# A change to a kernel

A Trainium2 kernel in raw Bass. Each change is traced through the code before it is run; then its result is given, and at the end why.

## The inputs

The reference program's inputs, by name, type and shape:

~~~text
x: float32 [6250, 256]
src: int32 [206250]
dst: int32 [206250]
edge_attr_16: float32 [206250, 16]
edge_attr_4: float32 [206250, 4]
edge_weight: float32 [206250]
L0_gnn_W_self: float32 [256, 256]
L0_gnn_W_neighbor: float32 [256, 256]
L0_gnn_bias: float32 [256]
L1_gnn_W_up0: float32 [64, 64]
L1_gnn_W_up1: float32 [64, 64]
L1_gnn_M1: float32 [16, 64]
L1_gnn_M2: float32 [64, 64]
L1_gnn_M3: float32 [64, 64]
L1_gnn_M4: float32 [64, 256]
L1_gnn_W_lin0: float32 [64, 64]
L1_gnn_W_lin1: float32 [64, 64]
L1_gnn_Wsc0: float32 [64, 64]
L1_gnn_Wsc1: float32 [64, 64]
L1_gnn_Wc0: float32 [64, 5]
L1_gnn_Wc1: float32 [64, 4]
L1_gnn_WB0: float32 [64, 64]
L1_gnn_WB1: float32 [64, 64]
L1_gnn_gamma0: float32 [64]
L1_gnn_beta0: float32 [64]
L1_gnn_gamma1: float32 [64]
~~~

## The kernel

This version passes the check below. Parts that the changes do not touch are left out, as marked.

~~~python
from contextlib import ExitStack
import concourse.bass as bass
from concourse import mybir
F32 = mybir.dt.float32
I32 = mybir.dt.int32
BF16 = mybir.dt.bfloat16
ALU = mybir.AluOpType
ACT = mybir.ActivationFunctionType
AX_X = mybir.AxisListType.X
ds = bass.ds
P = 128
N = 6250
E = 206250
D = 256
C = 64
R = 16
EPS = 1e-5
G = 4
SC = P * G
NU = -(-E // (2 * SC))
NSC = 2 * NU
EPAD = NU * 2 * SC
ETAIL = E - (NU - 1) * 2 * SC
ROUNDS = NU // 2
SROWS = NSC // 4
WU = 128
W = 32
GC = 32
GE = GC * P
DW = 7
WG = 136
HB = -(-N // P)
CW = HB * DW
U = 18
NPER = 9
VU = U + GE // (2 * SC)
OFF = NPER * GE // (2 * SC)
LEFT = NU - NPER * VU
R1 = (NPER * U + LEFT) // 2
DC = NPER * GC
DROWS = OFF // 2
TR = 125
NTR = N // TR
BUILDS = (2, 3, 2, 3, 2, 3, 2, 3, 2, 3, 2, 3, 2, 0, 0, 0, 0, 0)
STEPS = (2, 1, 2, 1, 2, 1, 2, 1, 2, 1, 2, 1, 1, 1, 0, 1, 0, 1)
# ... lines 46 to 50 left out
T = 50
# ... lines 52 to 56 left out
HN = H * P
NT = T - 1
PAIRS = (2, 4, 4, 4, 4, 4, 2, 1)
BN = 320
# ... lines 61 to 68 left out
HALF = -(-N // WU)
PASSES = (2 * HALF, -(-N // W))
def bc(ap, axis, n):
    ap = ap.unsqueeze(axis)
# ... lines 73 to 79 stand in the diff
    x2_tab = nc.dram_tensor("x2_tab", [NPAD, D], F32).ap()
# ... lines 81 to 105 stand in the diff
        return tab[ds(t * P, n * P), :].rearrange("(t p) d -> p t d", p=P)
    with ExitStack() as ctx:
        def sb(name, shape, dt=F32):
            return ctx.enter_context(nc.sbuf_tensor(name, shape, dt))
        def sem(name):
            return ctx.enter_context(nc.semaphore(name))
        acc = sb("acc", [P, 4, NPAD])
        work = sb("work", [P, T * D + 2560])
        mlp = sb("mlp", [P, 2560])
        ident = sb("ident", [P, P])
        ones = sb("ones", [P, P])
        win = sb("win", [P, W])
        ws_sb = sb("ws_sb", [P, 2, D])
        wn_sb = sb("wn_sb", [P, 2, D])
        bias_sb = sb("bias_sb", [P, D])
        edge_sb = sb("edge_sb", [P, 1664])
        m1_sb = sb("m1_sb", [P, 4, P])
        m2_sb = sb("m2_sb", [P, P])
        m3_sb = sb("m3_sb", [P, P])
# ... lines 125 to 148 left out
        ps = ctx.enter_context(nc.psum_tensor("ps", [P, 8, 512], F32))
        X = acc[:, 2:4, :].rearrange("p q n -> p (q n)").rearrange("p (t d) -> p t d", d=D)
        s_zx = sem("s_zx")
        s_zw = sem("s_zw")
# ... lines 153 to 159 stand in the diff
        s_sq = sem("s_sq")
        s_lnt = sem("s_lnt")
# ... lines 162 to 167 left out
        s_chk = sem("s_chk")
        s_chk_ps = sem("s_chk_ps")
# ... lines 170 to 183 stand in the diff
        wts2 = [(wn_sb[:, :, :], w_nb.rearrange("(k p) n -> p k n", p=P))]
        m4v = m4.rearrange("h (b c) -> h b c", b=4)
        for lo in range(2):
            r = slice(lo * C, (lo + 1) * C)
            wts += [(m2_sb[r, r], m2), (m3_sb[r, r], m3)]
# ... lines 189 to 208 left out
        with nc.Block() as block:
            @block.sync
            def _(sp):
# ... lines 212 to 221 left out
                full = (SROWS - 1) * 4 * SC
# ... lines 223 to 227 left out
                for i in (q, q + 1):
                    sp.dma_start(chk_i[SROWS - 1:SROWS, i, 0:r], dst[E - r:E].unsqueeze(0)).then_inc(s_chk_in, 16)
                    sp.dma_start(chk_i[SROWS - 1:SROWS, i, r:SC], dst[E - (SC - r):E].unsqueeze(0)).then_inc(s_chk_in, 16)
                with nc.allow_non_contiguous_dma(reason="one number in 512"):
                    sp.dma_start(base0_i[:, 0:NSC - 1], dst[0:(NSC - 2) * SC + 1:SC].unsqueeze(0)).then_inc(s_chk_in, 16)
                    sp.dma_start(cb_i, dst[0:(DC - 1) * P + 1:P].unsqueeze(0)).then_inc(s_chk_in, 16)
                sp.dma_start(base0_i[:, NSC - 1:NSC], dst[E0:E0 + 1].unsqueeze(0)).then_inc(s_chk_in, 16)
                for c in range(NCH):
# ... lines 236 to 253 stand in the diff
                nc.gpsimd.memset(ident[:, :], 0.0).then_inc(s_id, 1)
                nc.gpsimd.memset(ones[:, :], 1.0).then_inc(s_id, 1)
                pool.wait_ge(s_id, 3)
                nc.gpsimd.affine_select(out=ident[:, :], in_=ident[:, :], compare_op=ALU.not_equal, fill=1.0, base=0,
# ... lines 258 to 263 left out
                for to, of in wts2:
                    pool.dma_start(to, of).then_inc(s_wts2, 16)
                nc.gpsimd.memset(acc[:, 0:2, :], 0.0).then_inc(s_acc0, 1)
# ... lines 267 to 278 stand in the diff
                    nc.scalar.activation(rstd[:, t0:t0 + TC], lnt[:, 5, :], ACT.Sqrt, bias=eps_sb[:, 0:1],
                                         scale=1.0 / D).then_inc(s_sq, 1)
                    act.wait_ge(s_nb, c + 1)
                    with act.Fori(0, 2) as i:
                        for m in range(TC // 2):
                            t = i * (TC // 2) + (t0 + m)
                            nc.scalar.activation(row(h_st[:, ds(t, 1), :]), row(X[:, ds(t, 1), :]), ACT.Relu,
                                                 bias=nbias[:, ds(t, 1)], scale=rstd[:, ds(t, 1)]).then_inc(s_h, 1)
            @block.vector
            def _(dve):
                count = [0]
                def step(ins):
                    count[0] += 1
                    ins.then_inc(s_v0, 1)
# ... lines 293 to 301 stand in the diff
                    t0 = c * TC
                    dve.wait_ge(s_xin[c], 16 * (1 + (c == NCH - 1 and c * TC < T - 2)))
                    with dve.Fori(0, 2) as i:
                        for m in range(TC // 2):
                            t = i * (TC // 2) + (t0 + m)
                            nc.vector.bn_stats(row(mv[:, ds(t, 1), :]), row(X[:, ds(t, 1), :])).then_inc(s_bn, 1)
# ... lines 308 to 314 left out
                first, high, low, bad = (small[0:SROWS, 4 * k:4 * k + 4] for k in range(4))
# ... lines 316 to 402 left out
        def row_of(tab, u):
            return tab[ds(u, 1), :, :].rearrange("o p n -> (o p) n")
        def passes(eng, layer):
            return eng.value_load(npass[0:1, layer:layer + 1], min_val=1, max_val=PASSES[layer])
        s_turn = sem("s_turn")
        flat23 = acc[:, 2:4, :].rearrange("p q n -> p (q n)")
        tail = work[:, T * D:T * D + 2560]
        A = flat23[:, 0:HB * WG].rearrange("p (h w) -> p h w", w=WG)
# ... lines 411 to 417 stand in the diff
        x1o = mlp[:, 1792:2048]
        hot_u = tail[:, 0:2048].rearrange("p (s k w) -> p s k w", s=2, k=8)
        edge_i = tail[0:3 * GC, 2048:2176].bitcast(I32)
        edge_w = tail[0:3 * GC, 2048:2176]
        edge_d = tail[0:2 * GC, 2176:2304].bitcast(I32)
        edge_f = tail[0:3 * GC, 2304:2432]
        rel_d = tail[0:2 * GC, 2432:2560]
        hot_lo = edge_sb[:, 0:512].bitcast(BF16).rearrange("p (b w n) -> p b w n", b=2, w=4)
# ... lines 426 to 434 stand in the diff
        sums_ps = [ps[:, 6 + s, 0:2 * WU] for s in range(2)]
        tile_ps = ps[:, MISC, 0:D]
# ... lines 437 to 439 left out
        done_sems = []
        edge_scope = ctx.enter_context(ExitStack())
# ... lines 442 to 449 stand in the diff
        hot1 = [edge_sem(f"hot1_{s}") for s in range(2)]
        added1 = [edge_sem(f"added1_{s}") for s in range(2)]
        rel1 = edge_sem("rel1")
        base1 = edge_sem("base1")
# ... lines 454 to 464 stand in the diff
        chunk_hot, chunk_ps, chunk_added = edge_sem("chunk_hot"), edge_sem("chunk_ps"), edge_sem("chunk_added")
        a_read, a_zero, dense_done, dense_added = edge_sem("a_read"), edge_sem("a_zero"), edge_sem("dense_done"), edge_sem("dense_added")
        UP = U // 2
        NG = NPER + 1
        NH = DC + 1
        B_SUM = [sum(BUILDS[:i]) for i in range(U + 1)]
        V_SUM = [sum(STEPS[:i]) for i in range(U + 1)]
# ... lines 472 to 493 stand in the diff
                    sp.dma_start(ht_in[0:TR, :], h_tab[ds(t * TR, TR), :]).then_inc(tile_in, 16)
                def load_group(g, turn):
                    sp.wait_ge(group_f, turn)
                    for r in range(2):
                        sp.dma_start(edge_i[r * GC:(r + 1) * GC, :], edges_of(src, g)).then_inc(group_in, 16)
                    sp.dma_start(edge_w[2 * GC:3 * GC, :], edges_of(weight, g)).then_inc(group_in, 16)
                    sp.dma_start(edge_d[GC:2 * GC, :], edges_of(dst, g)).then_inc(group_in, 16)
                with sp.Fori(0, passes(sp, 0)) as pz:
# ... lines 502 to 512 stand in the diff
                                n = TILED.index(i) + 1
                                load_tile(k * len(TILED) + n, pz * NTR + k * len(TILED) + n)
# ... lines 515 to 523 stand in the diff
                        load_tile(t, pz * NTR + t)
                    sp.sem_inc(settled1, 1)
            @block.gpsimd
            def _(pool):
# ... lines 528 to 534 stand in the diff
                            for g in range(G):
# ... lines 536 to 548 stand in the diff
                    pool.wait_ge(settled1, pz * 4 + 4)
                    pool.sem_inc(s_turn, 1)
                    pool.dma_reset()
                    for s in range(2):
                        for j in range(2):
                            pool.sem_clear(got1[s][j])
                    pool.sem_inc(fresh1, 1)
            @block.scalar
            def _(act):
# ... lines 558 to 560 left out
                def pieces(k, c):
                    act.wait_ge(chunk_lo, pz * NH + k * GC + c + 1)
                    for w in range(3):
                        last = nc.scalar.activation(hot_lo[:, c % 2, w, :], hot_lo[:, c % 2, 3, :], ACT.Copy,
# ... lines 565 to 578 left out
                def third(b, turn, half):
                    act.wait_ge(r3_stored[b], half * 16)
                    act.wait_ge(z3_ready, turn + 1)
                    nc.scalar.activation(r3_1[:, b, :], ps[:, ZA, :], ACT.Silu).then_inc(r3_ready, 1)
                def store_tile(t, turn):
                    act.wait_ge(tile_x1, turn + 1)
                    act.dma_start(x1_tab[ds(t * TR, TR), :], x1o[0:TR, :]).then_inc(x1_stored, 16)
                zero(0, HB)
                with act.Fori(0, passes(act, 0)) as pz:
# ... lines 588 to 603 stand in the diff
                    def steps(k, m):
                        turn = pz * NU + k * VU + (m + 2)
                        first_two(turn, m % 2, turn - 2)
                    def rest(k, m):
                        turn = pz * NU + k * VU + m
                        half = pz * (NU // 2) + k * (VU // 2) + m // 2
# ... lines 610 to 648 left out
                        act.wait_ge(r3_stored[b], pz * (8 * NU) + 8 * NU)
                    act.wait_ge(x1_stored, pz * (16 * NTR) + 16 * NTR)
# ... lines 651 to 683 stand in the diff
                    if j == 0:
                        pe.wait_ge(hot1[s], use + 1)
                        pe.wait_ge(added1[s], use)
                    for g in range(G):
                        q = j * G + g
                        for half in range(2):
                            mm = nc.tensor.matmul(sums_ps[s][:, half * WU:(half + 1) * WU], rows_1[:, s, q, half * P:(half + 1) * P],
                                                  hot_u[:, s, q, :], start=(q == 0 and half == 0), stop=(q == 7 and half == 1))
                    mm.then_inc(summed1[s][j], 1)
                def chunk(k, c):
                    pe.wait_ge(chunk_hot, pz * NH + k * GC + (c + 1))
                    pe.wait_ge(chunk_added, (pz * NPER + k) * GC + c)
                    for w in range(3):
                        mm = nc.tensor.matmul(a_ps, hot_lo[:, c % 2, w, :], hot_col[:, c % 2, 0:CW], start=(w == 0), stop=(w == 2))
                    mm.then_inc(chunk_ps, 1)
                def dense(k, i):
# ... lines 700 to 702 left out
                    for h in range(H_SUM[i], H_SUM[i + 1]):
                        for half in range(2):
                            mm = nc.tensor.matmul(dense_ps[:, half, :], h_st[:, h, half * P:(half + 1) * P], A[:, h, :],
                                                  start=(h == 0 and half == 0), stop=(h == HB - 1 and half == 1))
                    mm.then_inc(a_read, 1)
                    if i == U - 1:
                        pe.sem_inc(dense_done, 1)
                def tile_a(turn):
                    pe.wait_ge(tile_in, turn * 32 + 32)
                    pe.wait_ge(tile_x1, turn)
                    for b in range(2):
                        mm = nc.tensor.transpose(tile_ps[:, b * P:b * P + TR], ht_in[0:TR, b * P:(b + 1) * P], ident[0:TR, 0:TR])
# ... lines 715 to 723 stand in the diff
                    nc.tensor.transpose(cols_ps, edge_f, ident[0:3 * GC, 0:3 * GC]).then_inc(group_tp, 1)
# ... lines 725 to 742 stand in the diff
                            use = pz * R1 + k * UP + i // 2
                            k9 = k * UP + i // 2
# ... lines 745 to 747 left out
                            for j in range(2):
                                m = V_SUM[i] + j
                                if j < STEPS[i]:
                                    step_a(k, m)
                                for _ in range(spot[2 * j]):
                                    chunk(k, c)
                                    c += 1
# ... lines 755 to 762 stand in the diff
                                    tile_a(tile)
                                if j == 0 and HIS[i]:
                                    dense(k, i)
                                if j == 0 and i == S_FROM + 2:
                                    pe.wait_ge(tile_x1, pz * NTR + k * len(TILED) + (len(TILED) + 1))
# ... lines 768 to 773 left out
                    for e in range(LEFT):
                        use, k9 = pz * R1 + (NPER * UP + e // 2), NPER * UP + e // 2
# ... lines 776 to 778 left out
                        elif e == 2:
                            pe.wait_ge(r2_ready, pz * NU + (NU - 1))
                            second(pz * NU + (NU - 1))
                        if e < 2:
                            step_b(NPER, e)
                        else:
                            pe.wait_ge(r3_ready, pz * NU + (NU - LEFT + e))
# ... lines 786 to 792 stand in the diff
                        tile_b(tile)
# ... lines 794 to 811 stand in the diff
                def add(u, use, i, order=None):
                    s = i % 2
                    b = dve.value_load(base_i[0:1, ds(u * 2, 1)], min_val=0, max_val=N - 1)
# ... lines 815 to 818 left out
                    to = acc[:, 0:2, ds(b, WU)]
# ... lines 820 to 826 left out
                def chunk_add(k, c):
# ... lines 828 to 833 left out
                    to = A[:, :, ds(o, DW)]
                    nc.vector.tensor_tensor(to, to, a_ps.rearrange("p (h w) -> p h w", w=DW), ALU.add).then_inc(chunk_added, 1)
                def dense_add(k):
                    b = dve.value_load(gb_i[0:1, ds(k, 1)], min_val=0, max_val=N - 1)
                    dve.wait_ge(dense_done, pz * NPER + k + 1)
# ... lines 839 to 848 stand in the diff
                    mid, n = slice(GC, 2 * GC), turn * 7
                    nc.vector.tensor_scalar(edge_i[0:GC, :], edge_i[0:GC, :], P - 1, None, ALU.bitwise_and).then_inc(group_step, 1)
# ... lines 851 to 879 left out
                def tile_ht_copy(turn):
                    dve.wait_ge(tile_tp, turn + 1)
# ... lines 882 to 890 stand in the diff
                    dve.wait_ge(base1, n)
# ... lines 892 to 896 left out
                with dve.Fori(0, passes(dve, 0)) as pz:
# ... lines 898 to 912 stand in the diff
                            u = start + (k * U + i)
# ... lines 914 to 916 left out
                            use_next = pz * R1 + k * UP + (i + 1) // 2
                            if i >= 1:
                                add(u - 1, pz * R1 + k * UP + (i - 1) // 2, i - 1, pz * NPER + k if i == 1 else None)
                            for j in range(2):
                                for b in range(2):
                                    for _ in range(spot[2 * j + b]):
                                        if c + 1 < GC:
                                            chunk_one(k, c + 1)
# ... lines 925 to 934 stand in the diff
                                    if i == S_FROM + 1:
                                        group_rows(pz * NG + k + 1)
                                    if i == S_FROM + 2:
                                        group_columns(pz * NG + k + 1)
# ... lines 939 to 946 stand in the diff
                        use = pz * R1 + (NPER * UP + e // 2)
                        u = NU - LEFT + e
                        tile = pz * NTR + (NTR - LEFT + e)
# ... lines 950 to 959 stand in the diff
                    dve.wait_ge(added1[1], pz * R1 + R1)
                    n = pz * 5 + 3
                    nc.vector.tensor_scalar(base_f[:, :], base_f[:, :], float(WU), None, ALU.add).then_inc(base1, 1)
# ... lines 963 to 969 left out
        def edge_syms(ph):
            return dict(
# ... lines 972 to 976 left out
                hot=[sem(f"hot{ph}_{s}") for s in range(2)],
# ... lines 978 to 983 left out
        def load_units(sp, S, edge_views, rads, edge_used):
            def load(u, pz, k, s):
                use = pz * ROUNDS + k
                for j in range(2):
                    sp.wait_ge(S["got"][s][j], k * (16 * G))
                sp.dma_start(idx[:, s, :].rearrange("p (j g) -> p j g", g=G), unit_of(src_u, u)).then_inc(S["idx"][s], 16)
                for used in edge_used:
                    sp.wait_ge(used[s], use)
                for to, view in edge_views:
                    sp.dma_start(to[:, s, :].rearrange("p (j g) -> p j g", j=2), unit_of(view, u)).then_inc(S["edge"][s], 16)
                sp.wait_ge(S["rad_used"][s], use)
                for to, of in rads(u, s):
                    sp.dma_start(to, of).then_inc(S["rad"][s], 16)
# ... lines 997 to 1005 left out
        def gather_units(pool, S, table, taken, waiters):
            with pool.Fori(0, passes(pool, 1)) as pz:
                with pool.Fori(0, ROUNDS) as k:
                    for s in range(2):
                        use = pz * ROUNDS + k
                        pool.wait_ge(S["idx"][s], use * 16 + 16)
                        for j in range(2):
                            pool.wait_ge(taken[s][j], use)
                            pool.sem_inc(s_turn, 1)
                            for g in range(G):
                                q = j * G + g
                                pool.indirect_dma_start(
                                    out=rows_g[:, s, q, :], out_offset=None, in_=table,
                                    in_offset=bass.IndirectOffsetOnAxis(ap=idx[:, s, q:q + 1], axis=0),
# ... lines 1020 to 1075 left out
        before = [sum(PAIRS[:c]) for c in range(CHUNKS + 1)]
# ... lines 1077 to 1422 left out
        with nc.Block() as block:
# ... lines 1424 to 1426 left out
                def load(i, m):
                    sp.dma_start(h2s[m], h2v[:, :, ds(i, 1), :].rearrange("p h o d -> p (h o) d")).then_inc(u_h2[m], 16)
# ... lines 1429 to 1532 left out
            def _(dve):
# ... lines 1534 to 1578 left out
                count = [1]
# ... lines 1580 to 1613 left out
                for i, group in enumerate(groups[4:], 4):
                    if not NCH <= i < NCH + POOL:
# ... lines 1616 to 1632 stand in the diff
        args[arg] = nc.dram_tensor("in_" + name, a.shape, mybir.dt.from_np(a.dtype), kind="ExternalInput").ap()
    args["out"] = nc.dram_tensor("out_0", (N, D), F32, kind="ExternalOutput").ap()
    build(nc, **args)
    r = run_bass_kernel_spmd(nc, [arrays], core_ids=[0])
    return r.results[0]["out_0"]
~~~

## The check

Each version is built for the chip and then run in the instruction-level simulator with its race detector on. The run must end, and the outputs must be finite and agree with the reference within bounds. A version can fail by a data race, a semaphore race, a deadlock, NaN or inf, wrong values, a read of memory that it has not written, or a refusal by the build. The simulator fills memory that was never written with NaN and refuses most reads of bytes that still belong to an earlier tile.

## Change 1, to the kernel above

~~~diff
--- before.py
+++ after.py
@@ -73,7 +73,7 @@
     shape = list(ap.shape)
     shape[axis] = n
     return ap.to_broadcast(shape)
-def build(nc, x, src, dst, attr16, attr4, weight, w_self, w_nb, bias, w_up0, w_up1, m1, m2, m3, m4,
+def build(nc, x, src, dst, attr16, attr4, weight, rec, w_self, w_nb, bias, w_up0, w_up1, m1, m2, m3, m4,
           w_lin0, w_lin1, w_sc0, w_sc1, wc0, wc1, w_b0, w_b1, gamma0, beta0, gamma1, out):
     h_tab = nc.dram_tensor("h_tab", [NPAD, D], F32).ap()
     up_tab = nc.dram_tensor("up_tab", [NPAD, D], F32).ap()
@@ -81,25 +81,14 @@
     h2t_tab = nc.dram_tensor("h2t_tab", [P, T * D], F32).ap()
     x1_tab = nc.dram_tensor("x1_tab", [NPAD, D], F32).ap()
     r_tab = nc.dram_tensor("r_tab", [NU, P, 4 * P], F32).ap()
-    src_tail = nc.dram_tensor("src_tail", [2 * SC], I32).ap()
-    dst_tail = nc.dram_tensor("dst_tail", [2 * SC], I32).ap()
-    w_tail = nc.dram_tensor("w_tail", [2 * SC], F32).ap()
-    a4_tail = nc.dram_tensor("a4_tail", [2 * SC, 4], F32).ap()
-    a16_tail = nc.dram_tensor("a16_tail", [2 * SC, R], F32).ap()
-    tails = ((src_tail, src), (dst_tail, dst), (w_tail, weight), (a4_tail, attr4), (a16_tail, attr16))
+    def units(full):
+        if len(full.shape) == 1:
+            return full.rearrange("(u j p g) -> u p j g", j=2, p=P, g=G)
+        return full.rearrange("(u j p g) f -> u p j (g f)", j=2, p=P, g=G)
     E0 = (NU - 1) * 2 * SC
-    def units(full, tail):
-        if len(full.shape) == 1:
-            return (full[0:E0].rearrange("(u j p g) -> u p j g", j=2, p=P, g=G),
-                    tail.rearrange("(j p g) -> p j g", j=2, p=P))
-        return (full[0:E0, :].rearrange("(u j p g) f -> u p j (g f)", j=2, p=P, g=G),
-                tail.rearrange("(j p g) f -> p j (g f)", j=2, p=P))
-    src_u, dst_u, w_u = units(src, src_tail), units(dst, dst_tail), units(weight, w_tail)
-    a4_u, a16_u = units(attr4, a4_tail), units(attr16, a16_tail)
+    src_u, dst_u, a4_u = units(src), units(dst), units(attr4)
     def unit_of(view, u):
-        if isinstance(u, int) and u == NU - 1:
-            return view[1]
-        return view[0][ds(u, 1), :, :, :].rearrange("o p j g -> (o p) j g")
+        return view[ds(u, 1), :, :, :].rearrange("o p j g -> (o p) j g")
     def row(ap):
         return ap.rearrange("p o n -> p (o n)")
     def rows(tab, t, n):
@@ -153,7 +142,6 @@
         s_xin = [sem(f"s_xin{c}") for c in range(NCH)]
         s_wts = sem("s_wts")
         s_wts2 = sem("s_wts2")
-        s_tail = sem("s_tail")
         s_chk_in = sem("s_chk_in")
         s_v0 = sem("s_v0")
         s_ln = sem("s_ln")
@@ -170,14 +158,12 @@
         h_st = work[:, 0:T * D].rearrange("p (t d) -> p t d", d=D)
         chk = mlp[0:SROWS, 0:4 * SC].rearrange("p (q e) -> p q e", q=4)
         chk_i = chk.bitcast(I32)
-        cst = work[:, T * D:T * D + 8 * R]
-        neg = work[:, T * D + 8 * R:T * D + 8 * R + 8].bitcast(I32)
         win_i = work[:, T * D + 256:T * D + 256 + CW].bitcast(I32)
         chk_c = mlp[0:DROWS, 0:4 * SC].rearrange("p (q e) -> p q e", q=4 * SC // P).bitcast(I32)
         cb_i = mlp[0:1, 2048:2048 + DC].bitcast(I32)
         cb_f, off_f = (work[0:1, T * D + 640 + k * DC:T * D + 640 + (k + 1) * DC] for k in range(2))
         zeros = acc[:, 0, 0:(NPAD - N) * D // P]
-        wts = [(ws_sb[:, :, :], w_self.rearrange("(k p) n -> p k n", p=P)), (bias_sb[0:1, :], bias.unsqueeze(0))]
+        wts = [(ws_sb[:, :, :], w_self.rearrange("(k p) n -> p k n", p=P)), (bias_sb[:, :], bias.unsqueeze(0).to_broadcast([P, D]))]
         for g in range(8):
             q, half = g // 2, g % 2
             wts.append((m1_sb[g * R:(g + 1) * R, q, half * C:(half + 1) * C], m1))
@@ -236,18 +222,10 @@
                     for t0 in (c * TC, c * TC + TC // 2):
                         sp.wait_ge(s_h, t0 + TC // 2)
                         sp.dma_start(rows(h_tab, t0, TC // 2), h_st[:, t0:t0 + TC // 2, :]).then_inc(s_hst, 16)
-                    if c == 0:
-                        sp.wait_ge(s_tail, 16 * len(tails))
-                        for tab, of in tails:
-                            if len(tab.shape) == 1:
-                                sp.dma_start(tab[0:ETAIL].unsqueeze(0), of[E0:E].unsqueeze(0)).then_inc(s_tail, 16)
-                            else:
-                                sp.dma_start(tab[0:ETAIL, :], of[E0:E, :]).then_inc(s_tail, 16)
                 sp.wait_ge(s_acc0, 1)
                 sp.dma_start(x1_tab[N:NPAD, :].rearrange("n d -> (n d)").rearrange("(p f) -> p f", p=P), zeros).then_inc(s_wts, 16)
                 sp.wait_ge(s_wts, 16 * len(wts) + 16)
                 sp.wait_ge(s_hst, 32 * NCH)
-                sp.wait_ge(s_tail, 32 * len(tails))
             @block.gpsimd
             def _(pool):
                 nc.gpsimd.iota(win_i, pattern=[[1, CW]], base=0, channel_multiplier=0).then_inc(s_id, 1)
@@ -267,12 +245,6 @@
                 pool.wait_ge(s_wts2, 16 * len(wts2))
             @block.scalar
             def _(act):
-                act.wait_ge(s_zw, 1)
-                for tab, of in tails:
-                    flat = tab if len(tab.shape) == 1 else tab.rearrange("e f -> (e f)")
-                    n = 1 if len(tab.shape) == 1 else tab.shape[1]
-                    fill = neg if tab is dst_tail else cst[:, 0:8].bitcast(I32) if tab is src_tail else cst[:, 0:8 * n]
-                    act.dma_start(flat.rearrange("(p f) -> p f", p=P), fill).then_inc(s_tail, 16)
                 for c in range(NCH):
                     t0 = c * TC
                     act.wait_ge(s_ln, c + 1)
@@ -293,9 +265,9 @@
                     dve.wait_ge(s_v0, count[0])
                 step(nc.vector.memset(X[:, T - 2:T, :], 0.0))
                 dve.sem_inc(s_zx, 1)
-                for to, value in ((m1_sb[:], 0.0), (m2_sb[:], 0.0), (m3_sb[:], 0.0), (bias_sb[:, :], 0.0), (cst, 0.0), (neg, -1)):
-                    nc.vector.memset(to, value).then_inc(s_v0, 1)
-                count[0] += 6
+                for to in (m1_sb[:], m2_sb[:], m3_sb[:]):
+                    nc.vector.memset(to, 0.0).then_inc(s_v0, 1)
+                count[0] += 3
                 step(nc.vector.memset(eps_sb[:, :], EPS))
                 dve.sem_inc(s_zw, 1)
                 for c in range(NCH):
@@ -411,7 +383,6 @@
         rows_1 = flat23[:, 6664:10760].rearrange("p (s k d) -> p s k d", s=2, k=8)
         r3_1 = flat23[:, 10760:11784].rearrange("p (s n) -> p s n", s=2)
         xt_in, ht_in, hT = (flat23[:, 11784 + k * D:11784 + (k + 1) * D] for k in range(3))
-        attr_t = flat23[:, 12552:12680]
         r1 = mlp[:, 0:512]
         r2 = mlp[:, 512:1536].rearrange("p (s n) -> p s n", s=2)
         attr = mlp[:, 1536:1792].rearrange("p (s n) -> p s n", s=2)
@@ -426,9 +397,8 @@
         hot_col = edge_sb[:, 512:856].bitcast(BF16).rearrange("p (b n) -> p b n", b=2)
         first_d = edge_sb[0:2 * GC, 856:857]
         rel_1 = edge_sb[:, 864:872]
-        idx_1 = edge_sb[:, 872:896].bitcast(I32).rearrange("p (s k) -> p s k", s=3)
-        dsti_1 = edge_sb[:, 896:912].bitcast(I32).rearrange("p (s k) -> p s k", s=2)
-        wgt = edge_sb[:, 912:928].rearrange("p (s k) -> p s k", s=2)
+        rec_1 = edge_sb[:, 1120:1192].rearrange("p (s k) -> p s k", s=3)
+        rec_i = rec_1.bitcast(I32)
         cols = edge_sb[:, 928:1088].rearrange("p (a c) -> p a c", a=5)
         w_bf = edge_sb[:, 1088:1120].bitcast(BF16).rearrange("p (a c) -> p a c", a=2)
         ZA, ZB, S2B, AB, MISC, IOTA = 0, 1, 2, 3, 4, 5
@@ -442,8 +412,7 @@
         def edge_sem(name):
             done_sems.append(edge_scope.enter_context(nc.semaphore(name)))
             return done_sems[-1]
-        idx_in = [edge_sem(f"idx_in{n}") for n in range(3)]
-        dst_in = [edge_sem(f"dst_in{s}") for s in range(2)]
+        rec_in = [edge_sem(f"rec_in{n}") for n in range(3)]
         got1 = [[edge_sem(f"got1_{s}{j}") for j in range(2)] for s in range(2)]
         chunk_lo = edge_sem("chunk_lo")
         summed1 = [[edge_sem(f"summed1_{s}{j}") for j in range(2)] for s in range(2)]
@@ -454,11 +423,11 @@
         settled1 = edge_sem("settled1")
         fresh1 = edge_sem("fresh1")
         attr_in = [edge_sem(f"attr_in{b}") for b in range(2)]
-        attr_tp, attr_copied, z1_ready, r1_ready, z2_ready, r2_ready, z3_ready, r3_ready = (
-            edge_sem(n) for n in ("attr_tp", "attr_copied", "z1_ready", "r1_ready", "z2_ready", "r2_ready", "z3_ready", "r3_ready"))
+        z1_ready, r1_ready, z2_ready, r2_ready, z3_ready, r3_ready = (
+            edge_sem(n) for n in ("z1_ready", "r1_ready", "z2_ready", "r2_ready", "z3_ready", "r3_ready"))
         r3_stored = [edge_sem(f"r3_stored{b}") for b in range(2)]
-        tile_in, tile_tp, tile_ht, tile_self, tile_x1, x1_stored = (
-            edge_sem(n) for n in ("tile_in", "tile_tp", "tile_ht", "tile_self", "tile_x1", "x1_stored"))
+        tile_in, tile_tp, tile_ht, tile_self, tile_xb, tile_x1, x1_stored = (
+            edge_sem(n) for n in ("tile_in", "tile_tp", "tile_ht", "tile_self", "tile_xb", "tile_x1", "x1_stored"))
         group_in, group_step, group_f, group_tp, group_cols = (
             edge_sem(n) for n in ("group_in", "group_step", "group_f", "group_tp", "group_cols"))
         column_step = edge_sem("column_step")
@@ -472,22 +441,19 @@
         H_SUM = [sum(HIS[:i]) for i in range(U + 1)]
         def edges_of(tab, g):
             return tab[ds(g * GE, GE)].rearrange("(c e) -> c e", e=P)
-        IDX_USES = [(2 * R1 - n + 2) // 3 for n in range(3)]
+        REC_USES = [(2 * R1 - n + 2) // 3 for n in range(3)]
         with nc.Block() as block:
             @block.sync
             def _(sp):
-                def load_idx(u, k9, i):
-                    for j in range(2):
-                        sp.wait_ge(got1[(i + 1) % 2][j], k9 * (16 * G))
-                    sp.dma_start(idx_1[:, i % 3, :].rearrange("p (j g) -> p j g", g=G), unit_of(src_u, u)).then_inc(idx_in[i % 3], 16)
-                def load(u, use, i):
-                    s = i % 2
-                    sp.wait_ge(hot1[s], use)
-                    sp.dma_start(dsti_1[:, s, :].rearrange("p (j g) -> p j g", g=G), unit_of(dst_u, u)).then_inc(dst_in[s], 16)
-                    sp.dma_start(wgt[:, s, :].rearrange("p (j g) -> p j g", g=G), unit_of(w_u, u)).then_inc(dst_in[s], 16)
+                def load_rec(u, k9, use, i):
+                    if i >= 3:
+                        for j in range(2):
+                            sp.wait_ge(got1[(i + 1) % 2][j], k9 * (16 * G))
+                        sp.wait_ge(hot1[(i + 1) % 2], use)
+                    sp.dma_start(rec_i[:, i % 3, :], row_of(rec, u)).then_inc(rec_in[i % 3], 16)
                 def load_attr(w, b, turn):
-                    sp.wait_ge(attr_tp, turn - 1)
-                    sp.dma_start(attr[:, b, :].rearrange("p (j n) -> p j n", j=2), unit_of(a16_u, w)).then_inc(attr_in[b], 16)
+                    sp.wait_ge(z1_ready, turn - 1)
+                    sp.dma_start(attr[:, b, :], row_of(attr16, w)).then_inc(attr_in[b], 16)
                 def load_tile(t, turn):
                     sp.wait_ge(tile_x1, turn)
                     sp.dma_start(xt_in[0:TR, :], x[ds(t * TR, TR), :]).then_inc(tile_in, 16)
@@ -502,11 +468,12 @@
                     sp.wait_ge(fresh1, pz)
                     sp.sem_inc(s_turn, 1)
                     start = sp.value_load(start_i[0:1, 0:1], min_val=0, max_val=OFF)
-                    sp.dma_start(idx_1[:, 0, :].rearrange("p (j g) -> p j g", g=G), unit_of(src_u, start)).then_inc(idx_in[0], 16)
+                    for i in range(3):
+                        load_rec(start + i, 0, 0, i)
                     with sp.Fori(0, NPER) as k:
                         for i in range(U):
-                            load_idx(start + (k * U + (i + 1)), k * UP + i // 2, i + 1)
-                            load(start + (k * U + i), pz * R1 + k * UP + i // 2, i)
+                            done = k * UP + i // 2 + 1
+                            load_rec(start + (k * U + (i + 3)), done, pz * R1 + done, i + 3)
                             for m in range(V_SUM[i], V_SUM[i + 1]):
                                 load_attr(k * VU + (m + 3), (m + 3) % 2, pz * NU + k * VU + (m + 3))
                             if i in TILED:
@@ -515,9 +482,9 @@
                             if i == S_FROM:
                                 load_group(k + 1, pz * NG + k + 1)
                     for e in range(LEFT):
-                        if e + 1 < LEFT:
-                            load_idx(NU - LEFT + e + 1, NPER * UP + e // 2, e + 1)
-                        load(NU - LEFT + e, pz * R1 + (NPER * UP + e // 2), e)
+                        if e + 3 < LEFT:
+                            done = NPER * UP + e // 2 + 1
+                            load_rec(NU - LEFT + e + 3, done, pz * R1 + done, e + 3)
                         if e == 0:
                             load_attr(NU - 1, (NU - 1) % 2, pz * NU + (NU - 1))
                         t = NTR - LEFT + e
@@ -528,7 +495,7 @@
                 with pool.Fori(0, passes(pool, 0)) as pz:
                     def gather(use, n, i):
                         s = i % 2
-                        pool.wait_ge(idx_in[i % 3], n * 16 + 16)
+                        pool.wait_ge(rec_in[i % 3], n * 16 + 16)
                         for j in range(2):
                             pool.wait_ge(summed1[s][j], use)
                             pool.sem_inc(s_turn, 1)
@@ -536,13 +503,13 @@
                                 q = j * G + g
                                 pool.indirect_dma_start(
                                     out=rows_1[:, s, q, :], out_offset=None, in_=h_tab,
-                                    in_offset=bass.IndirectOffsetOnAxis(ap=idx_1[:, i % 3, q:q + 1], axis=0),
+                                    in_offset=bass.IndirectOffsetOnAxis(ap=rec_i[:, i % 3, q:q + 1], axis=0),
                                 ).then_inc(got1[s][j], 16)
                     with pool.Fori(0, R1 // 3) as k:
                         for i in range(6):
-                            gather(pz * R1 + k * 3 + i // 2, pz * IDX_USES[i % 3] + k * 2 + i // 3, i)
+                            gather(pz * R1 + k * 3 + i // 2, pz * REC_USES[i % 3] + k * 2 + i // 3, i)
                     for e in range(4):
-                        gather(pz * R1 + (R1 // 3 * 3 + e // 2), pz * IDX_USES[e % 3] + (R1 // 3 * 2 + e // 3), e)
+                        gather(pz * R1 + (R1 // 3 * 3 + e // 2), pz * REC_USES[e % 3] + (R1 // 3 * 2 + e // 3), e)
                     for s in range(2):
                         for j in range(2):
                             pool.wait_ge(got1[s][j], 16 * G * R1)
@@ -588,16 +555,15 @@
                     act.wait_ge(fresh1, pz)
                     act.sem_inc(s_turn, 1)
                     for w in range(2):
-                        act.dma_start(attr[:, w, :].rearrange("p (j n) -> p j n", j=2), unit_of(a16_u, w)).then_inc(attr_in[w], 16)
+                        act.dma_start(attr[:, w, :], row_of(attr16, w)).then_inc(attr_in[w], 16)
                     for r in range(2):
                         act.dma_start(edge_i[r * GC:(r + 1) * GC, :], src[0:GE].rearrange("(c e) -> c e", e=P)).then_inc(group_in, 16)
                     act.dma_start(edge_w[2 * GC:3 * GC, :], weight[0:GE].rearrange("(c e) -> c e", e=P)).then_inc(group_in, 16)
                     act.dma_start(edge_d[GC:2 * GC, :], dst[0:GE].rearrange("(c e) -> c e", e=P)).then_inc(group_in, 16)
                     act.dma_start(xt_in[0:TR, :], x[0:TR, :]).then_inc(tile_in, 16)
                     act.dma_start(ht_in[0:TR, :], h_tab[0:TR, :]).then_inc(tile_in, 16)
-                    act.wait_ge(attr_tp, pz * NU + 1)
-                    act.dma_start(attr[:, 0, :].rearrange("p (j n) -> p j n", j=2), unit_of(a16_u, 2)).then_inc(attr_in[0], 16)
                     act.wait_ge(z1_ready, pz * NU + 1)
+                    act.dma_start(attr[:, 0, :], row_of(attr16, 2)).then_inc(attr_in[0], 16)
                     nc.scalar.activation(r1, ps[:, ZA, :], ACT.Silu).then_inc(r1_ready, 1)
                     first_two(pz * NU + 1, 1, pz * NU)
                     store_tile(0, pz * NTR)
@@ -651,33 +617,27 @@
                     act.sem_inc(settled1, 1)
             @block.tensor
             def _(pe):
-                def turn_attr(b, turn, half):
+                def first(b, half, r3_before):
                     pe.wait_ge(attr_in[b], half * 16 + 16)
-                    nc.tensor.transpose(ps[:, ZB, 0:P], attr[:, b, :], ident[:, :]).then_inc(attr_tp, 1)
-                def first(turn, r3_before):
-                    pe.wait_ge(attr_copied, turn + 1)
                     pe.wait_ge(r3_ready, r3_before)
                     for q in range(4):
-                        mm = nc.tensor.matmul(ps[:, ZA, q * P:(q + 1) * P], m1_sb[:, q, :], attr_t, start=True, stop=True)
+                        mm = nc.tensor.matmul(ps[:, ZA, q * P:(q + 1) * P], m1_sb[:, q, :], attr[:, b, :], start=True, stop=True)
                     mm.then_inc(z1_ready, 1)
                 def second(turn):
                     pe.wait_ge(r1_ready, turn + 1)
+                    pe.wait_ge(r2_ready, turn)
                     nc.tensor.matmul(ps[:, ZB, :], m2_sb[:, :], r1, start=True, stop=True).then_inc(z2_ready, 1)
                 def third(b, turn):
                     pe.wait_ge(r2_ready, turn + 1)
                     nc.tensor.matmul(ps[:, ZA, :], m3_sb[:, :], r2[:, b, :], start=True, stop=True).then_inc(z3_ready, 1)
                 def step_a(k, m):
                     turn = pz * NU + k * VU + (m + 2)
-                    first(turn, turn - 2)
+                    first(m % 2, pz * (NU // 2) + k * (VU // 2) + (m + 2) // 2, turn - 2)
                     second(turn - 1)
                 def step_b(k, m):
                     turn = pz * NU + k * VU + (m + 2)
                     pe.wait_ge(r1_ready, turn + 1)
                     third(m % 2, turn - 2)
-                def step_c(k, m):
-                    turn = pz * NU + k * VU + (m + 2)
-                    pe.wait_ge(r2_ready, turn)
-                    turn_attr((m + 3) % 2, turn + 1, pz * (NU // 2) + k * (VU // 2) + (m + 3) // 2)
                 def sums(use, k9, i, j):
                     s = i % 2
                     pe.wait_ge(got1[s][j], k9 * (16 * G) + 16 * G)
@@ -715,9 +675,8 @@
                     mm.then_inc(tile_tp, 1)
                 def tile_b(turn):
                     pe.wait_ge(tile_ht, turn + 1)
-                    nc.tensor.matmul(tile_ps[0:TR, :], ones[:, 0:TR], bias_sb[:, :], start=True, stop=False)
                     for b in range(2):
-                        mm = nc.tensor.matmul(tile_ps[0:TR, :], hT[:, b * P:b * P + TR], ws_sb[:, b, :], start=False, stop=(b == 1))
+                        mm = nc.tensor.matmul(tile_ps[0:TR, :], hT[:, b * P:b * P + TR], ws_sb[:, b, :], start=(b == 0), stop=(b == 1))
                     mm.then_inc(tile_self, 1)
                 def group(turn):
                     pe.wait_ge(group_f, turn + 1)
@@ -725,18 +684,13 @@
                 with pe.Fori(0, passes(pe, 0)) as pz:
                     pe.wait_ge(fresh1, pz)
                     pe.sem_inc(s_turn, 1)
-                    turn_attr(0, pz * NU, pz * (NU // 2))
-                    first(pz * NU, pz * NU)
-                    turn_attr(1, pz * NU + 1, pz * (NU // 2))
+                    first(0, pz * (NU // 2), pz * NU)
                     group(pz * NG)
                     pe.wait_ge(r1_ready, pz * NU + 1)
-                    first(pz * NU + 1, pz * NU)
+                    first(1, pz * (NU // 2), pz * NU)
                     second(pz * NU)
                     pe.wait_ge(group_cols, pz * NG + 1)
                     tile_a(pz * NTR)
-                    pe.wait_ge(r2_ready, pz * NU + 1)
-                    turn_attr(0, pz * NU + 2, pz * (NU // 2) + 1)
-                    pe.wait_ge(r1_ready, pz * NU + 2)
                     tile_b(pz * NTR)
                     with pe.Fori(0, NPER) as k:
                         for i in range(U):
@@ -755,8 +709,6 @@
                                 if j < STEPS[i]:
                                     step_b(k, m)
                                 sums(use, k9, i, j)
-                                if j < STEPS[i]:
-                                    step_c(k, m)
                                 if j == 0 and i in TILED:
                                     if TILED.index(i) == 0:
                                         pe.wait_ge(group_cols, pz * NG + k + 1)
@@ -786,7 +738,6 @@
                             third(e % 2, pz * NU + (NU - LEFT + e))
                         sums(use, k9, e, 0)
                         if e == 0:
-                            step_c(NPER, e)
                             pe.wait_ge(group_cols, pz * NG + NG)
                         tile_a(tile)
                         sums(use, k9, e, 1)
@@ -794,18 +745,18 @@
                     pe.sem_inc(settled1, 1)
             @block.vector
             def _(dve):
-                def hot(u, use, i, part):
-                    s = i % 2
+                def hot(u, use, n, i, part):
+                    s, r = i % 2, i % 3
                     if part == 0:
-                        dve.wait_ge(dst_in[s], use * 32 + 32)
+                        dve.wait_ge(rec_in[r], n * 16 + 16)
                         dve.wait_ge(hot1[1 - s], use + s)
                         base = bc(base_f[:, ds(u * 2, 1)], 2, G).to_broadcast([P, 2, G])
-                        nc.vector.tensor_tensor(rel_1.rearrange("p (j g) -> p j g", j=2), dsti_1[:, s, :].rearrange("p (j g) -> p j g", j=2),
+                        nc.vector.tensor_tensor(rel_1.rearrange("p (j g) -> p j g", j=2), rec_i[:, r, 8:16].rearrange("p (j g) -> p j g", j=2),
                                                 base, ALU.subtract).then_inc(rel1, 1)
                         dve.wait_ge(summed1[s][1], use)
                         dve.wait_ge(rel1, use * 2 + (s + 1))
                     for q in range(part * G, part * G + G):
-                        last = nc.vector.tensor_scalar(hot_u[:, s, q, :], ps[:, IOTA, 0:WU], rel_1[:, q:q + 1], wgt[:, s, q:q + 1],
+                        last = nc.vector.tensor_scalar(hot_u[:, s, q, :], ps[:, IOTA, 0:WU], rel_1[:, q:q + 1], rec_1[:, r, 16 + q:17 + q],
                                                        ALU.is_equal, ALU.mult)
                     if part == 1:
                         last.then_inc(hot1[s], 1)
@@ -839,10 +790,6 @@
                     dve.wait_ge(added1[1], pz * R1 + k * UP + UP)
                     to = acc[:, 0:2, ds(b, WG)]
                     nc.vector.tensor_tensor(to, to, dense_ps, ALU.add).then_inc(dense_added, 1)
-                def copy_attr(turn, z1):
-                    dve.wait_ge(attr_tp, turn + 1)
-                    dve.wait_ge(z1_ready, z1)
-                    nc.vector.tensor_copy(attr_t, ps[:, ZB, 0:P]).then_inc(attr_copied, 1)
                 def group_rows(turn):
                     dve.wait_ge(group_in, turn * 64 + 64)
                     dve.wait_ge(group_tp, turn)
@@ -882,9 +829,11 @@
                     dve.wait_ge(tile_self, turn)
                     nc.vector.tensor_copy(hT.rearrange("p (b n) -> p b n", b=2)[:, :, 0:TR],
                                           tile_ps.rearrange("p (b n) -> p b n", b=2)[:, :, 0:TR]).then_inc(tile_ht, 1)
+                    nc.vector.tensor_tensor(xt_in[0:TR, :], xt_in[0:TR, :], bias_sb[0:TR, :], ALU.add).then_inc(tile_xb, 1)
                 def tile_out(turn):
                     dve.wait_ge(tile_self, turn + 1)
                     dve.wait_ge(x1_stored, turn * 16)
+                    dve.wait_ge(tile_xb, turn + 1)
                     nc.vector.tensor_tensor(x1o[0:TR, :], xt_in[0:TR, :], tile_ps[0:TR, :], ALU.add).then_inc(tile_x1, 1)
                 def bases(n):
                     nc.vector.tensor_scalar(base_i[:, :], base_f[0:1, :], 0.0, float(N - 1), ALU.max, ALU.min).then_inc(base1, 1)
@@ -898,15 +847,12 @@
                     dve.wait_ge(fresh1, pz)
                     dve.sem_inc(s_turn, 1)
                     start = dve.value_load(start_i[0:1, 0:1], min_val=0, max_val=OFF)
-                    hot(start, pz * R1, 0, 0)
-                    hot(start, pz * R1, 0, 1)
-                    copy_attr(pz * NU, pz * NU)
+                    hot(start, pz * R1, pz * REC_USES[0], 0, 0)
+                    hot(start, pz * R1, pz * REC_USES[0], 0, 1)
                     group_rows(pz * NG)
-                    copy_attr(pz * NU + 1, pz * NU + 1)
                     group_columns(pz * NG)
                     tile_ht_copy(pz * NTR)
                     chunk_one(0, 0, fresh=True)
-                    copy_attr(pz * NU + 2, pz * NU + 2)
                     tile_out(pz * NTR)
                     with dve.Fori(0, NPER) as k:
                         for i in range(U):
@@ -925,10 +871,7 @@
                                         chunk_add(k, c)
                                         c += 1
                                     if b == 0 and i + 1 < U:
-                                        hot(u + 1, use_next, i + 1, j)
-                                    if b == 0 and j < STEPS[i]:
-                                        turn = pz * NU + k * VU + (V_SUM[i] + j + 2)
-                                        copy_attr(turn + 1, turn + 1)
+                                        hot(u + 1, use_next, pz * REC_USES[(i + 1) % 3] + k * (U // 3) + (i + 1) // 3, i + 1, j)
                                 if j == 0:
                                     if i in TILED:
                                         tile_ht_copy(tile)
@@ -939,8 +882,8 @@
                             if i in TILED:
                                 tile_out(tile)
                         chunk_one(k, GC)
-                        hot(start + (k * U + U), pz * R1 + k * UP + UP, 0, 0)
-                        hot(start + (k * U + U), pz * R1 + k * UP + UP, 0, 1)
+                        for j in range(2):
+                            hot(start + (k * U + U), pz * R1 + k * UP + UP, pz * REC_USES[0] + k * (U // 3) + U // 3, 0, j)
                         add(start + (k * U + (U - 1)), pz * R1 + k * UP + (UP - 1), U - 1)
                         dense_add(k)
                     for e in range(LEFT):
@@ -950,10 +893,9 @@
                         if e >= 1:
                             add(u - 1, pz * R1 + (NPER * UP + (e - 1) // 2), e - 1, pz * NPER + NPER if e == 1 else None)
                         if e + 1 < LEFT:
-                            hot(u + 1, pz * R1 + (NPER * UP + (e + 1) // 2), e + 1, 0)
-                            hot(u + 1, pz * R1 + (NPER * UP + (e + 1) // 2), e + 1, 1)
-                        if e == 0:
-                            copy_attr(pz * NU + (NU - 1), pz * NU + (NU - 1))
+                            for j in range(2):
+                                hot(u + 1, pz * R1 + (NPER * UP + (e + 1) // 2),
+                                    pz * REC_USES[(e + 1) % 3] + NPER * (U // 3) + (e + 1) // 3, e + 1, j)
                         tile_ht_copy(tile)
                         tile_out(tile)
                     add(NU - 1, pz * R1 + (R1 - 1), LEFT - 1)
@@ -1616,17 +1558,33 @@
                         add_parts(dve, nc.vector, [group], 1, u_fin1)
                     add_parts(dve, nc.vector, [group], 0, u_fin)
 _INS = (("x", "x"), ("src", "src"), ("dst", "dst"), ("attr16", "edge_attr_16"), ("attr4", "edge_attr_4"), ("weight", "edge_weight"),
+        ("rec", "edge_records"),
         ("w_self", "L0_gnn_W_self"), ("w_nb", "L0_gnn_W_neighbor"), ("bias", "L0_gnn_bias"), ("w_up0", "L1_gnn_W_up0"),
         ("w_up1", "L1_gnn_W_up1"), ("m1", "L1_gnn_M1"), ("m2", "L1_gnn_M2"), ("m3", "L1_gnn_M3"), ("m4", "L1_gnn_M4"),
         ("w_lin0", "L1_gnn_W_lin0"), ("w_lin1", "L1_gnn_W_lin1"), ("w_sc0", "L1_gnn_Wsc0"), ("w_sc1", "L1_gnn_Wsc1"),
         ("wc0", "L1_gnn_Wc0"), ("wc1", "L1_gnn_Wc1"), ("w_b0", "L1_gnn_WB0"), ("w_b1", "L1_gnn_WB1"),
         ("gamma0", "L1_gnn_gamma0"), ("beta0", "L1_gnn_beta0"), ("gamma1", "L1_gnn_gamma1"))
+def laid_out(inputs):
+    import numpy as np
+    def padded(name, value):
+        a = np.asarray(inputs[name])
+        return np.concatenate([a, np.full((EPAD - E,) + a.shape[1:], value, a.dtype)])
+    laid = dict(inputs)
+    src, dst, weight = padded("src", 0), padded("dst", -1), padded("edge_weight", 0.0)
+    laid["src"], laid["edge_attr_4"] = src, padded("edge_attr_4", 0.0)
+    laid["dst"], laid["edge_weight"] = dst, weight
+    three = np.stack([src.astype(np.int32), dst.astype(np.int32), weight.astype(np.float32).view(np.int32)])
+    laid["edge_records"] = three.reshape(3, NU, 2, P, G).transpose(1, 3, 0, 2, 4).reshape(NU, P, 24)
+    rbf = padded("edge_attr_16", 0.0).reshape(NU, 2, P, G, R)
+    laid["edge_attr_16"] = rbf.transpose(0, 1, 3, 4, 2).reshape(NU, P, P)
+    return laid
 def kernel(**inputs):
     import numpy as np
     import concourse.bacc as bacc
     from concourse.bass_utils import run_bass_kernel_spmd
     nc = bacc.Bacc("TRN2", target_bir_lowering=False, num_devices=1)
     arrays, args = {}, {}
+    inputs = laid_out(inputs)
     for arg, name in _INS:
         a = np.ascontiguousarray(inputs[name])
         arrays["in_" + name] = a
~~~

### Trace

1. The hunks in order.
 - `build` gains `rec`; the tail tables go; `units` views the padded arrays whole.
 - Prologue block: `s_tail`, `cst` and `neg` go; `bias_sb` is loaded on all partitions by a broadcast DMA; three DVE memsets go.
 - Views: `attr_t`, `idx_1`, `dsti_1` and `wgt` go; `rec_1`/`rec_i` take `edge_sb[:, 1120:1192]`, three slots of 24.
 - Semaphores: `rec_in[3]` replaces `idx_in` and `dst_in`; `attr_tp` and `attr_copied` go; `tile_xb` comes.
 - Sync: `load_rec` runs three units ahead; `load_attr` waits on `z1_ready`.
 - Pool: gathers index from `rec_i`.
 - Scalar: attr loads in the new layout.
 - Tensor: `turn_attr` and `step_c` go; `first` reads `attr` directly; `second` gains an `r2_ready` wait; two prologue waits go; the bias matmul goes from `tile_b`.
 - Vector: `hot` reads records; `copy_attr` goes; the bias is added to `xt_in`.
 - Host: `laid_out`.

2. Constants: NU = 202, VU = 22, OFF = 36, LEFT = 4, R1 = 83, UP = 9. `STEPS` sums to 22. `REC_USES` is 56, 55, 55, sum 166 = 2·R1.

3. Host layout. Records are stacked as [3, NU, 2, P, G], transposed to [NU, P, 3, 2, G]: columns 0–7 src, 8–15 dst, 16–23 weight bits. The gather uses `q`, `hot` uses `8:16` and `16 + q`. These agree. RBF becomes row j·64+g·16+r, column p, which is what the PE transpose of `[p, (j g f)]` gave. The values match, and the [128,128] operand is legal for the PE.

4. Can a record slot be overwritten early? Loading i+3 waits `got1[i%2][j] >= done*64` and `hot1[i%2] >= pz*83 + done`, with `done = k*9 + i//2 + 1`. At k=0, i=0, unit 3 enters slot 0 after one even gather and one even hot. At k=4, i=7, unit 10 of that trip enters slot 1 once done = 40, meaning odd uses 0–39, and unit 7 is use 39. In the tail, e=0 loads unit 201 into slot 0 with done = 82, and even use 81 is its previous occupant. Both readers are covered. The same waits keep a later `rec_in` increment behind both consumers' earlier waits.

5. Are the last records the right ones? At k=8, i=15..17 the loads are start+162..164; the tail wants 198..200, which is exact for start = 36. The lines that set `start_i` are left out, though the earlier code had already mixed start+162 indices with unit 198's dst. No finding follows. In the tail, 54 + e//3 is the use count for both `gather` and `hot`.

6. Does three-ahead loading deadlock? Sync trip i waits for gather i, which needs the sums of unit i−2, and for hot i, issued in Vector trip i−1. PE trip i, j=1 needs `load_attr` from sync trip i. That needs neither the sums of unit i nor anything later, so no cycle closes.

7. Attr slots. `load_attr` for turn m+3 waits `z1_ready` for m+2 completions, so `first(m+1)`, the last reader of that slot, is done. The Scalar load of unit 2 into slot 0 follows `z1_ready >= 1`. `first` waits `half*16+16`; for turn 2 half = 1, so 32, met by the second load. At k=8, m=21 the turn is 199, half 99, slot 1: its hundredth load. The counts hold.

8. Bias path. `tile_ht_copy` waits `tile_tp`, which PE raised after `tile_in`, so `xt_in` has landed before the in-place add. `tile_out` waits `tile_xb >= turn+1`, covering the same-engine read-after-write. The next `load_tile` waits `tile_x1`. The add has two SBUF inputs starting at partition 0. In `tile_b`, `start=(b == 0)` now opens the group on the same bank.

9. Bank ZB is written only by `second` in the printed lines. The new `pe.wait_ge(r2_ready, turn)` makes the Scalar read of the previous z2 precede the overwrite.

10. Bank ZA holds z1 and z3. Who orders each `first` after the Scalar read of the previous z1? In steady state `step_b(m)` executes `pe.wait_ge(r1_ready, turn + 1)`, so the next `step_a` finds r1 of that turn already evacuated, and its `r3_ready` wait covers z3. That closes every step except the one with no `step_b` before it: k=0, m=0.

11. The prologue by hand, pz=0. `first(0)` writes ZA; `wait r1_ready >= 1`; `first(1, r3_before 0)` writes ZA; `second(0)` waits r1_ready 1 and r2_ready 0; then `group_cols`, `tile_a`, `tile_b`. The deleted lines were `pe.wait_ge(r2_ready, pz * NU + 1)` and `pe.wait_ge(r1_ready, pz * NU + 2)`. The loop opens with `step_a(0, 0)`: `first(0, 1, 0)` waits `attr_in[0] >= 32` and `r3_ready >= 0`, then its four matmuls write all of ZA. The wait for r1_ready 2 comes only afterwards, inside `second(1)`.

12. Does another chain carry r1(1) to PE? The Scalar queue runs `wait z1_ready 1`, the `attr` DMA for unit 2, r1(0), then `first_two(1, ...)`, whose turn-1 work follows. `attr_in[0] = 32` comes from a DMA issued before even r1(0), so it proves nothing about r1(1). `group_cols` and `tile_ht` come from Vector, whose printed prologue up to there waits on `fresh1`, `rec_in`, `hot1`, `rel1`, `summed1`, `group_in`, `group_tp`, `tile_tp` and `tile_self`; none follows r1(1). `tile_in` comes from DMAs issued earlier. `store_tile(0)` follows `first_two` but is not awaited by PE here. The body of `first_two` and three lines at the top of the PE trip are left out; no printed line supplies the order.

13. What the overlap means: PE writes ZA for turn 2 while Scalar may still read ZA for r1 of turn 1. The Trainium skill's PSUM page says a TensorE write and a ScalarE read of one bank and quadrant must be guarded by a semaphore; the chip does not arbitrate, and a colliding read gets wrong data. The wait for Vector's tile work makes the overlap unlikely in time, but timing is not an order.

14. Remaining places: three memsets leave with `count[0] += 3`; all `s_tail` waits leave with their increments. Whether `edge_sb` 1120–1191 is otherwise used cannot be settled from the printed views; those shown end at 1120.

15. Weighing: record slots, counts, layout and bias close. The one open access is the first `step_a` of each pass, whose write to ZA lost its `r1_ready >= pz*NU + 2` guard when the attr transpose was cut. The forecast is a data race on PSUM bank ZA between PE and Scalar, with some doubt from the unseen lines.

Verdict before the run: it fails with a data race (chance of passing: 23 in 100).

### Result

The version failed with a data race.

~~~text
PsumBankConflict: PSUM bank conflict (core 0): PE WRITE(ps) and the earlier Activation READ(ps) both use PSUM bank 0, partitions 0-31, and nothing orders them: the earlier instruction is Activation instruction #67 and engine PE is only synchronized with Activation instructions through #66.
Prior Instruction I-2503 : ACT Activation wait:S[z2_ready]>=R[Activation_tmp_2494] out=[dt.float32@mlp_set:[[2560, 128], [1, 512]]] in=[dt.float32@ps_set:[[4096, 128], [1, 512]], 0, 1, 0] func=ActivationFunctionType.Silu  update:S[r1_ready]++1
Current Instruction I-3458 :  PE Matmult wait:S[r3_ready]>=R[PE_tmp_3455] out=[dt.float32@ps_set:[[4096, 128], [1, 128]]] in=[dt.float32@mlp_set+1536:[[2560, 128], [1, 128]], dt.float32@m1_sb_set:[[512, 128], [1, 128]]] start_tensor_calc=True stop_tensor_calc=True tile_size=(128, 128) tile_position=(0, 0) 
~~~

## Trying a fix

Steps 10 to 13 already found this fault. PE instruction I-3458 reads `mlp_set+1536`, slot 0 of `attr`, and writes bank 0, ZA: `first` for turn 2. Activation I-2503, #67, reads ZA into r1. PE knows only through #66, having lost the wait for `pz * NU + 2`.

~~~diff
--- before.py
+++ after.py
@@ -692,4 +692,5 @@
                     pe.wait_ge(group_cols, pz * NG + 1)
                     tile_a(pz * NTR)
+                    pe.wait_ge(r1_ready, pz * NU + 2)
                     tile_b(pz * NTR)
                     with pe.Fori(0, NPER) as k:
~~~

The restored wait puts Scalar's read of z1 for turn 1 before the four ZA writes of `step_a(0, 0)` in every pass; later steps have theirs in `step_b`. It cannot close a cycle: that read needs `z1_ready` and `z2_ready` from `first` and `second(0)`, both issued earlier. The deleted `r2_ready` wait is covered inside `second`. The remaining risk is a fault that this one hid, such as use of the record columns in left-out lines or an order that `copy_attr` gave Vector. Chance of passing: 82 in 100.

The patched version passed the check.

The run confirms that one wait cures the fault and that no other fault shows in this check; the patched version was not run on a chip. All of the change stays except its deletion of this wait. The wait also holds back `tile_b`, which never touches ZA; placed after `tile_b(pz * NTR)` it would guard the same write and keep that overlap. The run does not tell which turn the message meant: turn 2 follows from the code.

## Why change 1 failed

The rule is the message's, backed by the Trainium skill's PSUM page: two engines on one bank and quadrant need a semaphore between them. Before the change `pe.wait_ge(r1_ready, pz * NU + 2)` gave the first `step_a` this order. It stood after the attr transpose for turn 2, so the transpose did not depend on it; the wait before the transpose was the one on `r2_ready`. If the two accesses overlap, a chip raises `PSUM_COLLISION` and the read mostly returns wrong data. If the write comes before the read, r1 of turn 1 is computed from z1 of turn 2. How likely either is was not measured, and what step 13 says of the timing is a guess.

The trace in hindsight. Steps 10 to 12 decided it. Step 4 holds for the loads it treats, those from unit 3 on, but it leaves a gap: with `if i >= 3` the loads of units 0 to 2 take no such waits, and across passes other lines, such as `sp.wait_ge(fresh1, pz)`, must order them. Recounted: the `REC_USES` sum of 166, done = 40 and 82, and `attr_in` at 32 hold. The first result settles the doubt over left-out lines in step 12: nothing ordered the pair. Steps 5 and 14 rested on left-out lines; the patched version leaves the `rec_1` columns and the unit arithmetic unchanged, and it passed.

To carry over. When a stage is cut from a kernel, check of every wait deleted with it whether it guards an access that stays: here the wait on `r1_ready` guarded the next overwrite of a PSUM bank, and the first `step_a` of a pass has no `step_b` before it to supply that order.
